# A change to a kernel

A Trainium2 kernel in raw Bass for eight cores. Each change is traced through the code before it is run; then its result is given, and at the end why.

## The reference

~~~python
import numpy as np
import jax
import jax.numpy as jnp
def _softmax(x, axis=-1):
    return jax.nn.softmax(x, axis=axis)
def _gelu(x):
    return jax.nn.gelu(x, approximate=True)
def _silu(x):
    return jax.nn.silu(x)
def _sigmoid(x):
    return jax.nn.sigmoid(x)
def _layernorm(x, axis=-1, eps=1e-5):
    m = jnp.mean(x, axis=axis, keepdims=True)
    v = jnp.var(x, axis=axis, keepdims=True)
    return (x - m) / jnp.sqrt(v + eps)
def _scatter_add(tgt, idx, src, axis=0):
    return tgt.at[idx].add(src)
def _segment_sum(src, seg, n):
    return jax.ops.segment_sum(src, seg, n)
kernel_name = 'mk_recurrent_d1_jaxref_1024_3e0338'
def setup_inputs(seed: int = 0):
    np.random.seed(seed)
    _w = jnp.asarray
    def _L0_attn_setup():
        import jax, jax.numpy as jnp
        import numpy as np
        B, S, D = (8, 2048, 1024)
        key = jax.random.key(seed)
        k1, k2, k3, k4 = jax.random.split(key, 4)
        return {'hidden_states': jax.random.normal(k1, (B, S, D), dtype=jnp.float32), 'w_dec_attn': jax.random.normal(k2, (D, D), dtype=jnp.float32), 'w_out': jax.random.normal(k3, (D, 2 * D), dtype=jnp.float32) * 0.02, 'b_out': jnp.zeros((D,), dtype=jnp.float32)}
    _L0_attn_in = _L0_attn_setup()
    def _L0_ffn_setup():
        import jax, jax.numpy as jnp
        import numpy as np
        HIDDEN = 1024
        INTER = 4096
        N_EXPERTS = 8
        TOP_K = 2
        INIT_STD = 0.02
        key = jax.random.key(seed)
        ks = jax.random.split(key, 6)
        x = jax.random.normal(ks[0], (2, 1024, HIDDEN), dtype=jnp.float32)
        Wg = jax.random.normal(ks[1], (N_EXPERTS, HIDDEN), dtype=jnp.float32) * INIT_STD
        W1 = jax.random.normal(ks[2], (N_EXPERTS, HIDDEN, INTER), dtype=jnp.float32) * INIT_STD
        b1 = jnp.zeros((N_EXPERTS, INTER), dtype=jnp.float32)
        W2 = jax.random.normal(ks[3], (N_EXPERTS, INTER, HIDDEN), dtype=jnp.float32) * INIT_STD
        b2 = jnp.zeros((N_EXPERTS, HIDDEN), dtype=jnp.float32)
        return {'x': x, 'Wg': Wg, 'W1': W1, 'b1': b1, 'W2': W2, 'b2': b2}
    _L0_ffn_in = _L0_ffn_setup()
    _d = {
        "L0_attn_hidden_states": _L0_attn_in["hidden_states"],
        "L0_attn_w_dec_attn": _L0_attn_in["w_dec_attn"],
        "L0_attn_w_out": _L0_attn_in["w_out"],
        "L0_attn_b_out": _L0_attn_in["b_out"],
        "L0_ffn_Wg": _L0_ffn_in["Wg"],
        "L0_ffn_W1": _L0_ffn_in["W1"],
        "L0_ffn_b1": _L0_ffn_in["b1"],
        "L0_ffn_W2": _L0_ffn_in["W2"],
        "L0_ffn_b2": _L0_ffn_in["b2"],
    }
    _x0 = _d["L0_attn_hidden_states"]
    _d["L0_attn_hidden_states"] = jax.random.normal(jax.random.fold_in(jax.random.key(seed), 1), (2, 8192, 1024), dtype=_x0.dtype)
    del _x0
    return _d
def reference(L0_attn_hidden_states, L0_attn_w_dec_attn, L0_attn_w_out, L0_attn_b_out, L0_ffn_Wg, L0_ffn_W1, L0_ffn_b1, L0_ffn_W2, L0_ffn_b2):
    def _L0_attn_ref(hidden_states, w_dec_attn, w_out, b_out):
        import jax, jax.numpy as jnp
        import numpy as np
        B, S, D = (8, 2048, 1024)
        b, s, d = hidden_states.shape
        q = hidden_states @ w_dec_attn
        scores = jnp.einsum('bid,bjd->bij', q, hidden_states)
        i_idx = jnp.arange(s)[:, None]
        j_idx = jnp.arange(s)[None, :]
        mask = j_idx < i_idx
        mask = mask.at[0, 0].set(True)
        attn = jax.nn.softmax(jnp.where(mask, scores, -jnp.inf), axis=-1)
        context = jnp.einsum('bij,bjd->bid', attn, hidden_states)
        combined = jnp.concatenate([hidden_states, context], axis=-1)
        out = jnp.tanh(combined @ w_out.T + b_out)
        return out
    def _L0_ffn_ref(x, Wg, W1, b1, W2, b2):
        import jax, jax.numpy as jnp
        import numpy as np
        HIDDEN = 1024
        INTER = 4096
        N_EXPERTS = 8
        TOP_K = 2
        INIT_STD = 0.02
        orig_shape = x.shape
        xt = x.reshape(-1, HIDDEN)
        T = xt.shape[0]
        logits = xt @ Wg.T
        topk_logits, topk_idx = jax.lax.top_k(logits, TOP_K)
        w = jax.nn.softmax(topk_logits, axis=-1)
        rows = jnp.arange(T)[:, None]
        gates = jnp.zeros((T, N_EXPERTS), xt.dtype).at[rows, topk_idx].add(w)
        h = jnp.einsum('th,ehi->tei', xt, W1) + b1
        h = jax.nn.gelu(h, approximate=False)
        o = jnp.einsum('tei,eih->teh', h, W2) + b2
        y = jnp.einsum('te,teh->th', gates, o)
        return y.reshape(orig_shape)
    x = L0_attn_hidden_states
    xn = _layernorm(x, axis=-1)
    s = _L0_attn_ref(xn, L0_attn_w_dec_attn, L0_attn_w_out, L0_attn_b_out)
    g = _silu(_L0_ffn_ref(xn, L0_ffn_Wg, L0_ffn_W1, L0_ffn_b1, L0_ffn_W2, L0_ffn_b2))
    x = x + s * g
    return x
~~~

## The kernel

This version passes the check below. Parts that the changes do not touch are left out, as marked.

~~~python
from contextlib import ExitStack
import numpy as np
import ml_dtypes
import concourse.bass as bass
import concourse.mybir as mybir
from concourse.bass_utils import run_bass_kernel_spmd
F32 = mybir.dt.float32
BF16 = mybir.dt.bfloat16
I32 = mybir.dt.int32
U8 = mybir.dt.uint8
AF = mybir.ActivationFunctionType
ALU = mybir.AluOpType
AX = mybir.AxisListType
D = 1024
NE = 8
S = 8192
TQ = 2048
# ... lines 18 to 30 stand in the diff
def n_chunks(u):
    c2, qt = UNITS[u]
    return 1 if qt == 2 * c2 else 2
def is_last(u):
    c2, qt = UNITS[u]
    return qt // 2 == c2
def key_tiles(u):
    c2, qt = UNITS[u]
# ... lines 39 to 41 left out
    return [16 + (c2 + 1) * 8 + i for i in range(8) if i * (nun - 2) // 8 == u - PAIR_U0[c2]]
def build_nc():
    nc = bass.Bass("TRN2", target_bir_lowering=False)
    def din(name, shape, dt=F32):
        return nc.dram_tensor(name, shape, dt, kind="ExternalInput").ap()
    def scratch(name, shape, dt=BF16):
        return nc.dram_tensor(name, shape, dt, kind="Internal").ap()
    d_xq, d_xk = din("xq", [TQ, D]), din("xk", [S, D])
# ... lines 50 to 56 stand in the diff
    d_cf = din("cnst_f", [128, 320])
    d_y = nc.dram_tensor("y", [TQ, D], F32, kind="ExternalOutput").ap()
    d_xs, d_os = scratch("x_sorted", [NSLOT, D]), scratch("o_sorted", [NSLOT, D])
    d_xT, d_ctx = scratch("xT_own", [128, NQT * D]), scratch("ctx_own", [TQ, D])
    d_gT = scratch("gates_T", [NE, TQ])
    with ExitStack() as stack:
        e = stack.enter_context
        def sem(name):
            return e(nc.semaphore(name))
        rA = e(nc.sbuf_tensor("rA", [128, 32 * KB], U8))
        rB = e(nc.sbuf_tensor("rB", [128, 32 * KB], U8))
        rC = e(nc.sbuf_tensor("rC", [128, 64 * KB], U8))
        rD = e(nc.sbuf_tensor("rD", [128, 64 * KB], U8))
        idb = e(nc.sbuf_tensor("idb", [128, 128], BF16))
        cb = e(nc.sbuf_tensor("cb", [128, 256], BF16))
        cf = e(nc.sbuf_tensor("cf", [128, 64], F32))
        masks = e(nc.sbuf_tensor("masks_sb", [128, 1024], BF16))
        wgT = e(nc.sbuf_tensor("wgT", [128, 64], BF16))
        stats = e(nc.sbuf_tensor("stats", [128, 64], F32))
# ... lines 76 to 79 left out
        pbuf = e(nc.sbuf_tensor("pbuf", [128, 2 * 1024], BF16))
        ptb = e(nc.sbuf_tensor("ptb", [128, 1024], BF16))
        cnb = e(nc.sbuf_tensor("cnb", [128, 1024], BF16))
        slot1 = e(nc.sbuf_tensor("slot1", [128, 16], I32))
        slot2 = e(nc.sbuf_tensor("slot2", [128, 16], I32))
        widx = e(nc.sbuf_tensor("widx", [128, NB * 16], I32))
# ... lines 86 to 92 stand in the diff
        q_fm = part(rB, 0, 32 * KB, BF16)
        wout = part(rB, 0, 32 * KB, BF16)
        ctx = part(rC, 0, 64 * KB, F32)
# ... lines 96 to 152 stand in the diff
        v_o, v_cT, v_y, v_out = sem("v_o"), sem("v_cT"), sem("v_y"), sem("v_out")
        a_step, a_xn, a_q, a_ge = sem("a_step"), sem("a_xn"), sem("a_q"), sem("a_ge")
        a_e, a_p, a_h, a_ta, a_si = sem("a_e"), sem("a_p"), sem("a_h"), sem("a_ta"), sem("a_si")
        block = e(nc.Block())
# ... lines 157 to 166 stand in the diff
            for i in range(1, 4):
                load_x(i)
            sp.dma_start(out=cb[:, :], in_=d_cb).then_inc(l_c, 16)
            for i in range(2):
                sp.dma_start(out=masks[:, i * 512:(i + 1) * 512], in_=d_mask[i]).then_inc(l_c, 16)
# ... lines 172 to 185 stand in the diff
            sp.dma_start(out=d_xT, in_=xT).then_inc(o_sp, 16)
            sp.wait_ge(v_gT, 1)
            sp.dma_start(out=d_gT, in_=gT_st[0:8, :]).then_inc(o_gT, 16)
            sp.wait_ge(t_q, 32)
            sp.wait_ge(t_lg, 16)
            sp.wait_ge(o_sp, 16)
            for u in range(NU):
                if u == 0:
                    for i in key_tiles(0) + key_tiles(1):
                        load_x(i)
                if u + 2 < NU:
                    for i in key_tiles(u + 2):
                        load_x(i)
                if is_last(u):
                    qt = UNITS[u][1]
                    sp.wait_ge(v_cn, qt + 1)
                    sp.dma_start(out=d_ctx[qt * 128:(qt + 1) * 128, :], in_=cnb[:, :]).then_inc(o_ctx, 16)
            def load_xg(b):
                if b >= 2:
                    sp.wait_ge(t_h, 32 * (b - 1))
# ... lines 206 to 250 stand in the diff
                        out=d_xs, out_offset=bass.IndirectOffsetOnAxis(ap=sl[:, tt:tt + 1], axis=0),
                        in_=xn_tm[:, tt * 1024:(tt + 1) * 1024], in_offset=None,
                        bounds_check=last_slot).then_inc(o_sc, 16)
            g.wait_ge(v_widx, 2)
            g.wait_ge(t_q, 32)
            g.wait_ge(t_lg, 16)
            g.wait_ge(o_sp, 16)
            for b in range(NB):
                if b >= 2:
                    g.wait_ge(a_h, 32 * (b - 1))
                g.indirect_dma_start(
                    out=b1s[:, (b % 2) * 32:(b % 2 + 1) * 32], out_offset=None, in_=d_b1,
# ... lines 263 to 305 stand in the diff
                else:
                    src = ktm[(i - 16) // 4 % 4][:, (i % 4) * 1024:(i % 4 + 1) * 1024]
                bank = TK[i % 2] if i < 24 else psK
                if i >= 24:
                    t.wait_ge(v_xT, i)
                for fc in range(8):
                    x = t.transpose(bank[:, fc * 128:(fc + 1) * 128], src[:, fc * 128:(fc + 1) * 128], idb[:, :])
                x.then_inc(t_xT, 1)
            t.wait_ge(l_c, 6 * 16)
            for i in range(4):
                turn(i)
            t.wait_ge(l_wdec, 8 * 16)
            for n in range(32):
                ts, fcp = divmod(n, 8)
                if fcp == 0:
                    t.wait_ge(v_xT, 4 * ts + 4)
# ... lines 322 to 331 left out
                elif n < 16:
                    if n == 12:
                        t.wait_ge(l_wg, 16)
                    for qt in range(4 * (n - 12), 4 * (n - 12) + 4):
                        t.wait_ge(v_xT, qt + 1)
# ... lines 337 to 341 left out
                elif n == 18:
# ... lines 343 to 345 left out
                    t.matmul(psX[:, 512:640], ones, mask, start=True, stop=True).then_inc(t_rt, 1)
# ... lines 347 to 355 left out
            def scores(u, c):
# ... lines 357 to 359 left out
                if c == 0:
                    t.wait_ge(v_xT, 16 + 8 * (c2 + 1))
# ... lines 362 to 378 left out
            def pv(u):
# ... lines 380 to 392 left out
                x.then_inc(t_pv, 1)
# ... lines 394 to 396 left out
            for u in range(NU):
                new = key_tiles(u - 1) if u else []
                if u + 1 < NU:
                    scores(u + 1, 0)
                turn_p(u)
                for i in new[0:1]:
                    turn(i)
                if u + 1 < NU:
                    scores(u + 1, 1)
                for i in new[1:2]:
                    turn(i)
                pv(u)
                for i in new[2:]:
                    turn(i)
# ... lines 411 to 419 stand in the diff
                    elif m == 0:
# ... lines 421 to 427 stand in the diff
                    t.wait_ge(v_o, b * NTT)
# ... lines 429 to 443 stand in the diff
                            x.then_inc(t_o, 1)
                    if ich % 2 == 1:
# ... lines 446 to 458 stand in the diff
            t.wait_ge(l_wo, 16 * 16)
            t.wait_ge(l_fc, 2 * 16)
            t.wait_ge(l_gT, 16)
            t.wait_ge(v_o, NB * NTT)
            for qt in range(NQT):
                sl = qt % 2
                if qt >= 2:
                    t.wait_ge(a_ta, qt - 1)
                if qt + 1 < NQT:
                    turn_c(qt + 1)
                if qt:
                    t.wait_ge(v_y, 2 * qt - 1)
                for dh in range(2):
                    x = t.matmul(psX[:, dh * 512:(dh + 1) * 512], f_gT[0:8, qt * 128:(qt + 1) * 128],
                                 f_b2[0:8, dh * 512:(dh + 1) * 512], start=True, stop=True)
                x.then_inc(t_yb, 1)
# ... lines 475 to 481 stand in the diff
                                     lhs[:, fc * 128:(fc + 1) * 128],
                                     wout[:, (src * 8 + fc) * 1024 + dh * 512:(src * 8 + fc) * 1024 + (dh + 1) * 512],
                                     start=(src == 0 and fc == 0), stop=False)
                for dh in range(2):
                    x = t.matmul(psS[:, sl * 1024 + dh * 512: sl * 1024 + (dh + 1) * 512], ones[0:1, :],
                                 f_bo[0:1, dh * 512:(dh + 1) * 512], start=False, stop=True)
                x.then_inc(t_out, 1)
        @block.vector
        def _(v):
            steps = [0]
            def step(inst):
                inst.then_inc(v_step, 1)
                steps[0] += 1
# ... lines 495 to 505 stand in the diff
                v.wait_ge(t_xT, i + 1)
                if i < 24:
                    bank = TK[i % 2]
                else:
                    bank = psK
                if i < 16:
                    v.tensor_copy(xT[:, i * 1024:(i + 1) * 1024], bank[:, :]).then_inc(v_xT, 1)
                else:
# ... lines 514 to 520 stand in the diff
                stat(i)
                if i >= 2:
                    evac(i - 2)
            evac(NQT - 2)
            evac(NQT - 1)
            def arr(k):
                return rt[:, k * 128:(k + 1) * 128]
            def te(a):
                return a.rearrange("p (t e) -> p t e", e=8)
            def by_t(a):
                return a.unsqueeze(2).to_broadcast([128, 16, 8])
            L, eq, oh1, L2, oh2, pos, cnt, incl, base = (arr(k) for k in range(9))
            col = rt[:, 1280:1536]
            m1, r1, m2, r2, d12, ex = (col[:, k * 16:(k + 1) * 16] for k in range(6))
# ... lines 535 to 541 stand in the diff
            v.wait_ge(t_lg, 16)
            step(v.tensor_copy(L, psX[:, 0:128]))
            def choose(src, m, r, oh):
                step(v.reduce_max(m, te(src), axis=AX.X))
                step(v.tensor_tensor(te(eq), te(src), by_t(m), ALU.is_ge))
                step(v.tensor_tensor(eq, eq, tie, ALU.mult))
                step(v.reduce_max(r, te(eq), axis=AX.X))
                step(v.tensor_tensor(te(oh), te(eq), by_t(r), ALU.is_equal))
            choose(L, m1, r1, oh1)
            step(v.scalar_tensor_tensor(L2, oh1, -1.0e30, L, ALU.mult, ALU.add))
            choose(L2, m2, r2, oh2)
            v.tensor_tensor(mask_b, oh1, oh2, ALU.add).then_inc(v_mask, 1)
# ... lines 554 to 557 left out
            step(v.tensor_tensor(g2, ex, g1, ALU.mult))
            step(v.tensor_tensor(te(eq), te(oh1), by_t(g1), ALU.mult))
            step(v.tensor_tensor(te(L2), te(oh2), by_t(g2), ALU.mult))
            v.tensor_tensor(gate_b, eq, L2, ALU.add).then_inc(v_gate, 1)
# ... lines 562 to 568 left out
            step(v.tensor_tensor(w3, n_e.to_broadcast([128, 8, NTHR]),
                                 thr.unsqueeze(1).to_broadcast([128, 8, NTHR]), ALU.is_gt))
            step(v.reduce_sum(nblk, w3, axis=AX.X))
            step(v.tensor_tensor_scan(bend, tie[:, 7:8].to_broadcast([128, 8]), nblk, 0.0, ALU.mult, ALU.add))
            step(v.tensor_tensor(bsta, bend, nblk, ALU.subtract))
            step(v.scalar_tensor_tensor(base.rearrange(et, t=16), bsta.unsqueeze(2).to_broadcast([128, 8, 16]),
                                        float(BT), base.rearrange(et, t=16), ALU.mult, ALU.add))
            v.tensor_tensor(te(pos), base.rearrange("p (e t) -> p t e", t=16), te(psX[:, 0:128]),
                            ALU.add).then_inc(v_cnt, 1)
            v.wait_ge(v_cnt, 1)
            for oh, s_f, s_i in ((oh1, s1f, slot1), (oh2, s2f, slot2)):
                step(v.tensor_tensor(eq, oh, pos, ALU.mult))
                step(v.reduce_sum(s_f, te(eq), axis=AX.X))
                v.tensor_copy(s_i[:, :], s_f).then_inc(v_slot, 1)
            w4 = wide[:, 0:8 * NB].rearrange("p (b e) -> p b e", e=8)
            step(v.tensor_tensor(w4, bend.unsqueeze(1).to_broadcast([128, NB, 8]),
# ... lines 585 to 596 stand in the diff
                stat(i)
                if i >= 18:
                    evac(i - 2)
            evac(22)
            evac(23)
            def softmax(u):
                c2, qt = UNITS[u]
                k = qt * 8 + c2
                sc = psS[:, (u % 2) * 1024:(u % 2) * 1024 + 512 * n_chunks(u)]
                v.wait_ge(t_s, u + 1)
                if is_last(u):
                    dg = sc[:, 512 * (n_chunks(u) - 1):512 * n_chunks(u)]
                    step(v.tensor_tensor(dg, dg, masks[:, 0:512] if qt == 0 else masks[:, 512:1024], ALU.add))
# ... lines 610 to 613 left out
                else:
                    v.scalar_tensor_tensor(nm[:, k:k + 1], mx, -1.0, nm[:, k - 1:k], ALU.mult, ALU.min).then_inc(v_nm, 1)
            def rescale(u):
# ... lines 617 to 619 left out
                v.wait_ge(t_pv, u + 1)
                if c2 == 0:
                    if qt == 4:
                        v.wait_ge(t_q, 32)
                    elif qt == 8:
                        v.wait_ge(o_sc, 32 * 16)
                    v.tensor_copy(c_t, psX[:, :]).then_inc(v_cx, 1)
                else:
                    v.scalar_tensor_tensor(c_t, c_t, alpha[:, k:k + 1], psX[:, :], ALU.mult, ALU.add).then_inc(v_cx, 1)
                if is_last(u):
                    step(v.tensor_tensor_scan(lsum[:, 0:c2 + 1], alpha[:, qt * 8:k + 1], rsum[:, qt * 8:k + 1], 0.0,
                                              ALU.mult, ALU.add))
                    step(v.reciprocal(lsum[:, 8:9], lsum[:, c2:c2 + 1]))
# ... lines 633 to 640 stand in the diff
            for u in range(NU):
                new = key_tiles(u - 1) if u else []
                for i in new[0:1]:
                    evac(i)
                if u + 1 < NU:
# ... lines 646 to 653 left out
            for b in range(NB):
                for k in range(NTT):
                    n = b * NTT + k
                    if k < NTT - 1:
# ... lines 658 to 666 stand in the diff
                if qt >= 2:
                    v.wait_ge(t_out, qt - 1)
                else:
                    v.wait_ge(t_w, NB * 16)
# ... lines 671 to 692 stand in the diff
            def step(inst):
                inst.then_inc(a_step, 1)
                steps[0] += 1
                s.wait_ge(a_step, steps[0])
            def norm(i):
                so = (i % 4) * 16
                var, neg, nb = stats[:, so + 13:so + 14], stats[:, so + 12:so + 13], stats[:, so + 14:so + 15]
                s.wait_ge(v_var, i + 1)
                step(s.activation(var, var, AF.Ln, bias=eps))
                step(s.activation(var, var, AF.Exp, scale=-0.5))
                step(s.activation(nb, neg, AF.Identity, scale=var))
                if i < 16:
                    dst = xn_tm[:, i * 1024:(i + 1) * 1024]
                else:
                    dst = ktm[(i - 16) // 4 % 4][:, (i % 4) * 1024:(i % 4 + 1) * 1024]
                    if i == 28:
# ... lines 709 to 715 stand in the diff
            for n in range(32):
                ts, fcp = divmod(n, 8)
                if n < 10:
                    norm(6 + n)
                s.wait_ge(t_q, n + 1)
                s.copy(q_fm[:, fcp * 2048 + ts * 512: fcp * 2048 + (ts + 1) * 512],
                       psS[:, (n % 4) * 512:(n % 4 + 1) * 512]).then_inc(a_q, 1)
                if n == 17:
                    s.wait_ge(v_gd, 1)
                    s.activation(rt[:, 1360:1376], rt[:, 1344:1360], AF.Exp).then_inc(a_ge, 1)
                if 22 <= n < 30:
                    norm(16 + n - 22)
            def softmax(u):
# ... lines 729 to 736 left out
                s.activation(pbuf[:, (u % 2) * 1024:(u % 2) * 1024 + w], psS[:, (u % 2) * 1024:(u % 2) * 1024 + w],
                             AF.Exp, bias=nm[:, k:k + 1], accum_out=rsum[:, k:k + 1]).then_inc(a_e, 1)
            def copy_p(u):
                w = 512 * n_chunks(u)
                s.wait_ge(t_p, u + 1)
                if u:
                    s.wait_ge(t_pv, u)
# ... lines 744 to 751 left out
            for b in range(NB):
                s.wait_ge(l_b1[b % 2], 16 * (b // 2 + 1))
                if b:
                    s.wait_ge(t_w, b * 16)
                else:
                    s.wait_ge(v_cn, NQT)
                for ich in range(32):
                    s.wait_ge(t_h, b * 32 + ich + 1)
                    s.activation(h_sb[:, ich * BT:(ich + 1) * BT], HB[ich % 2][:, 0:BT], AF.Gelu,
                                 bias=b1s[:, (b % 2) * 32 + ich:(b % 2) * 32 + ich + 1]).then_inc(a_h, 1)
            s.wait_ge(t_w, NB * 16)
            for qt in range(NQT):
                sl = qt % 2
                s.wait_ge(t_out, qt + 1)
                if qt >= 2:
                    s.wait_ge(v_out, qt - 1)
                s.activation(f_th[sl], psS[:, sl * 1024:(sl + 1) * 1024], AF.Tanh).then_inc(a_ta, 1)
                s.wait_ge(v_y, 2 * qt + 2)
                s.activation(f_sg[sl], f_y[sl], AF.Silu).then_inc(a_si, 1)
    return nc
# ... lines 772 to 783 stand in the diff
    cf[:, 64:192] = (np.arange(128) % 16 != 0)
    cf[:, 192:320] = 8 - np.arange(128) % 8
    shared = {
        "w_dec": arr("L0_attn_w_dec_attn").reshape(8, 128, D),
# ... lines 788 to 797 stand in the diff
        "cnst_bf": np.concatenate([
            np.triu(np.ones((128, 128), dtype=np.float32), k=1),
            np.ones((128, 128), dtype=np.float32)], axis=1).astype(ml_dtypes.bfloat16),
        "cnst_f": cf,
    }
    in_maps = []
    i, j = np.arange(128)[:, None], np.arange(512)[None, :]
    for core in range(8):
        s, m = core // 4, core % 4
        allow = np.broadcast_to(j < m * 128 + i, (2, 128, 512)).copy()
# ... lines 808 to 810 left out
        im["xk"] = np.ascontiguousarray(x[s])
        im["xq"] = np.ascontiguousarray(x[s].reshape(16, 4, 128, D)[:, m]).reshape(TQ, D)
        im["masks"] = np.where(allow, np.float32(0.0), np.float32(NEG)).astype(ml_dtypes.bfloat16)
# ... lines 814 to 827 left out
~~~

## The check

Each version is built for the chip and then run in the instruction-level simulator with its race detector on. The run must end, and the outputs must be finite and agree with the reference within bounds. A version can fail by a data race, a semaphore race, a deadlock, NaN or inf, wrong values, a read of memory that it has not written, or a refusal by the build. The simulator fills memory that was never written with NaN and refuses most reads of bytes that still belong to an earlier tile. The race detector takes semaphore waits and drains, with what follows from them, as order. Queue order serves between TensorE's matmuls and transposes, except in the row-tile case below; on another engine it does not order a compute instruction's write after an earlier compute instruction's read, whatever the distance. It also counts as data races, when nothing orders them, two engines on one PSUM bank and 32-partition quadrant, reads included; two matmuls from different row tiles of one tiling mode into one bank and quadrant; and two Pool instructions in which different Q7 cores both read or both write the same 16 partitions, the cores being counted from each operand's start partition. A wait on an engine's compute instruction covers its earlier compute instructions. Most reads of SBUF or PSUM bytes last written under another tensor's name are refused, padding included.

## Change 1, to the kernel above

~~~diff
--- before.py
+++ after.py
@@ -18,13 +18,13 @@
 NQT = 16
 NEG = -3.0e38
 KB = 1024
-BT = 384
+BT = 256
 NTT = BT // 128
 NB = (2 * TQ - NE) // BT + NE
 NSLOT = NB * BT
 NTHR = -(-TQ // BT)
-RING = 24
 NPC = 32
+NWROW = NE * 16 * 128
 UNITS = [(c2, qt) for c2 in range(8) for qt in range(2 * c2, NQT)]
 NU = len(UNITS)
 PAIR_U0 = [min(u for u in range(NU) if UNITS[u][0] == c) for c in range(8)] + [NU]
@@ -50,7 +50,7 @@
     d_mask = din("masks", [2, 128, 512], BF16)
     d_wdec, d_wout = din("w_dec", [8, 128, D]), din("w_out", [16, 128, D])
     d_bout, d_wg = din("b_out", [1, D]), din("WgT", [128, 64])
-    d_w1, d_w2 = din("W1r", [NE * 16 * 128, 2048]), din("W2r", [NE * 16 * 128, 2048])
+    d_w1, d_w2 = din("W1r", [NWROW + 128, 2048]), din("W2r", [NWROW + 128, 2048])
     d_b1, d_b2 = din("b1r", [NE * 128, 32]), din("b2", [NE, D])
     d_idb = din("ident_bf", [128, 128], BF16)
     d_cb = din("cnst_bf", [128, 256], BF16)
@@ -86,7 +86,6 @@
         b1idx = e(nc.sbuf_tensor("b1idx", [128, NB], I32))
         gw = e(nc.sbuf_tensor("gw", [128, 32], F32))
         b1s = e(nc.sbuf_tensor("b1s", [128, 64], F32))
-        zero = cnb
         def part(r, lo, size, dt):
             return r[:, lo:lo + size].bitcast(dt)
         xT = part(rA, 0, 32 * KB, BF16)
@@ -96,57 +95,60 @@
         wdec = part(rC, 16 * KB, 16 * KB, BF16)
         xn_tm = part(rC, 32 * KB, 32 * KB, BF16)
         h_sb = part(rC, 0, 64 * BT, BF16)
-        xg = [part(rC, 24 * KB + i * 16 * BT, 16 * BT, BF16) for i in range(2)]
-        ost = [part(rC, 36 * KB + i * 2 * KB, 2 * KB, BF16) for i in range(6)]
-        f_x = [part(rC, 48 * KB + i * 4 * KB, 4 * KB, F32) for i in range(2)]
-        f_xT = [part(rC, 56 * KB + i * 2 * KB, 2 * KB, BF16) for i in range(2)]
-        f_ctx = [part(rC, 60 * KB + i * 2 * KB, 2 * KB, BF16) for i in range(2)]
+        xg = [part(rA, 12 * KB, 4 * KB, BF16), part(rC, 16 * KB, 4 * KB, BF16)]
+        ost = [part(rC, 20 * KB + i * 2 * KB, 2 * KB, BF16) for i in range(4)]
         kfm = [part(rD, i * 16 * KB, 8 * KB, BF16) for i in range(4)]
         ktm = [part(rD, i * 16 * KB + 8 * KB, 8 * KB, BF16) for i in range(4)]
         rt = part(rD, 32 * KB, 8 * KB, F32)
         gT_st = part(rD, 56 * KB, 4 * KB, BF16)
-        xst0 = [part(rD, 40 * KB + i * 4 * KB, 4 * KB, F32) for i in range(4)]
-        xst1 = [part(rA, 16 * KB + i * 4 * KB, 4 * KB, F32) for i in range(4)]
-        ring = [part(rA, i * 4 * KB, 4 * KB, BF16) for i in range(8)]
+        xst = [part(rD, 40 * KB + i * 4 * KB, 4 * KB, F32) for i in range(4)]
+        xst += [part(rA, i * 4 * KB, 4 * KB, F32) for i in range(3)]
+        ring = [part(rA, (16 + i * 4) * KB, 4 * KB, BF16) for i in range(4)]
+        ring += [part(rC, (28 + i * 4) * KB, 4 * KB, BF16) for i in range(5)]
         ring += [part(rD, i * 4 * KB, 4 * KB, BF16) for i in range(16)]
-        f_o1 = [part(rA, i * 2 * KB, 2 * KB, BF16) for i in range(2)]
-        f_o2 = [part(rA, 4 * KB + i * 2 * KB, 2 * KB, BF16) for i in range(2)]
-        f_cT = [part(rA, 8 * KB + i * 2 * KB, 2 * KB, BF16) for i in range(2)]
-        f_th = [part(rA, 12 * KB + i * 2 * KB, 2 * KB, BF16) for i in range(2)]
-        f_sg = [part(rA, 16 * KB + i * 2 * KB, 2 * KB, BF16) for i in range(2)]
-        f_y = [part(rA, 20 * KB + i * 4 * KB, 4 * KB, F32) for i in range(2)]
-        f_gT = part(rD, 0, 4 * KB, BF16)
-        f_b2 = part(rD, 4 * KB, 2 * KB, BF16)
-        f_bo = part(rD, 6 * KB, 2 * KB, BF16)
+        ring += [part(rC, (48 + i * 4) * KB, 4 * KB, BF16) for i in range(4)]
+        ring += [part(rA, i * 4 * KB, 4 * KB, BF16) for i in range(3)]
+        f_x = [part(rD, i * 4 * KB, 4 * KB, F32) for i in range(4)]
+        f_xT = [part(rD, (16 + i * 2) * KB, 2 * KB, BF16) for i in range(4)]
+        f_ctx = [part(rA, (16 + i * 2) * KB, 2 * KB, BF16) for i in range(4)]
+        f_cT = [part(rA, (24 + i * 2) * KB, 2 * KB, BF16) for i in range(2)]
+        f_gT = part(rA, 28 * KB, 4 * KB, BF16)
+        f_y = [part(rC, (28 + i * 4) * KB, 4 * KB, F32) for i in range(2)]
+        f_th = [part(rC, (36 + i * 2) * KB, 2 * KB, BF16) for i in range(2)]
+        f_sg = [part(rC, (40 + i * 2) * KB, 2 * KB, BF16) for i in range(2)]
+        f_b2, f_bo = part(rC, 44 * KB, 2 * KB, BF16), part(rC, 46 * KB, 2 * KB, BF16)
+        f_o1 = [part(rD, (28 + i * 2) * KB, 2 * KB, BF16) for i in range(4)]
+        f_o2 = [part(rD, (36 + i * 2) * KB, 2 * KB, BF16) for i in range(4)]
         tri, ones = cb[:, 0:128], cb[:, 128:256]
         eps, mp1 = cf[:, 0:1], cf[:, 2:4]
         pidx, pcol = cf[:, 8:24], cf[:, 1:2]
         thr, bnum = cf[:, 24:24 + NTHR], cf[:, 40:40 + NB]
         cf_r = part(rD, 60 * KB, KB, F32)
         rst, tie = cf_r[:, 0:128], cf_r[:, 128:256]
-        def xst(i):
-            return (xst0 if i < 24 else xst1)[i % 4]
+        def xs_at(i):
+            return (i % 4, i // 4 + 1) if i < 24 else (4 + (i - 24) % 3, (i - 24) // 3 + 1)
         psS = e(nc.psum_tensor("psS", [128, 2048], F32))
         psX = e(nc.psum_tensor("psX", [128, 1024], F32))
         psT = e(nc.psum_tensor("psT", [128, 1024], BF16))
         psK = e(nc.psum_tensor("psK", [128, 1024], BF16))
         TK = [psT, psK]
         HB = [psT[:, :].bitcast(F32), psK[:, :].bitcast(F32)]
-        psO = [psS[:, 0:1024], psS[:, 1024:2048], psX[:, :]]
+        psO = [psS[:, 0:1024], psS[:, 1024:2048]]
         l_c, l_wg, l_wdec = sem("l_c"), sem("l_wg"), sem("l_wdec")
-        l_x = [sem(f"l_x{i}") for i in range(4)]
-        l_w = [sem(f"l_w{i}") for i in range(RING)]
+        l_x = [sem(f"l_x{i}") for i in range(7)]
+        l_w = [sem(f"l_w{i}") for i in range(NPC)]
         l_xg, l_b1 = [sem("l_xg0"), sem("l_xg1")], [sem("l_b10"), sem("l_b11")]
         l_wo, l_fc, l_gT = sem("l_wo"), sem("l_fc"), sem("l_gT")
-        l_f, l_o = [sem("l_f0"), sem("l_f1")], [sem("l_o0"), sem("l_o1")]
-        o_fill, o_sc, o_sp, o_gT, o_ctx = (sem(n) for n in ("o_fill", "o_sc", "o_sp", "o_gT", "o_ctx"))
-        o_os = [sem(f"o_os{i}") for i in range(6)]
-        o_y = [sem("o_y0"), sem("o_y1")]
+        l_f = [sem(f"l_f{i}") for i in range(4)]
+        l_fx, l_o = [sem(f"l_fx{i}") for i in range(4)], [sem(f"l_o{i}") for i in range(4)]
+        o_sc, o_sp, o_gT, o_ctx = (sem(n) for n in ("o_sc", "o_sp", "o_gT", "o_ctx"))
+        o_os = [sem(f"o_os{i}") for i in range(4)]
+        o_y = [sem(f"o_y{i}") for i in range(4)]
         t_xT, t_q, t_lg, t_rt, t_gT = (sem(n) for n in ("t_xT", "t_q", "t_lg", "t_rt", "t_gT"))
         t_s, t_p, t_pv = sem("t_s"), sem("t_p"), sem("t_pv")
         t_h, t_w, t_o = sem("t_h"), sem("t_w"), sem("t_o")
         t_cT, t_out, t_yb = sem("t_cT"), sem("t_out"), sem("t_yb")
-        v_step, v_zero, v_var, v_xT = sem("v_step"), sem("v_zero"), sem("v_var"), sem("v_xT")
+        v_step, v_var, v_xT = sem("v_step"), sem("v_var"), sem("v_xT")
         v_mask, v_gd, v_gate, v_cnt, v_gT, v_slot, v_widx = (
             sem(n) for n in ("v_mask", "v_gd", "v_gate", "v_cnt", "v_gT", "v_slot", "v_widx"))
         v_nm, v_cx, v_cn = sem("v_nm"), sem("v_cx"), sem("v_cn")
@@ -157,10 +159,11 @@
         @block.sync
         def _(sp):
             def load_x(i):
-                if i >= 4:
-                    sp.wait_ge(a_xn, i - 3)
+                sl, turn = xs_at(i)
+                if turn > 1:
+                    sp.wait_ge(a_xn, i - 3 if i < 24 else i - 2)
                 src = d_xq[i * 128:(i + 1) * 128, :] if i < 16 else d_xk[(i - 16) * 128:(i - 15) * 128, :]
-                sp.dma_start(out=xst(i), in_=src).then_inc(l_x[i % 4], 16)
+                sp.dma_start(out=xst[sl], in_=src).then_inc(l_x[sl], 16)
             load_x(0)
             sp.dma_start(out=cf[:, :], in_=d_cf[:, 0:64]).then_inc(l_c, 16)
             sp.dma_start(out=idb[:, :], in_=d_idb).then_inc(l_c, 16)
@@ -172,14 +175,8 @@
             sp.dma_start(out=cf_r, in_=d_cf[:, 64:320]).then_inc(l_c, 16)
             for i in range(4, 16):
                 load_x(i)
-            sp.wait_ge(v_zero, 1)
-            nr = NSLOT // 128
-            xs3 = d_xs.rearrange("(p r) d -> p r d", p=128)
-            for i in range(6):
-                load_x(16 + i)
-                lo, hi = nr * i // 6, nr * (i + 1) // 6
-                sp.dma_start(out=xs3[:, lo:hi, :],
-                             in_=zero[:, :].unsqueeze(1).to_broadcast([128, hi - lo, 1024])).then_inc(o_fill, 16)
+            for i in range(16, 22):
+                load_x(i)
             load_x(22)
             load_x(23)
             sp.wait_ge(v_xT, 16)
@@ -206,45 +203,50 @@
                 sp.dma_start_transpose(out=xg[b % 2].rearrange("p (c n) -> p c n", c=8),
                                        in_=d_xs[b * BT:(b + 1) * BT, :]).then_inc(l_xg[b % 2], 16)
             def load_f(qt):
-                sl = qt % 2
-                sp.dma_start(out=f_x[sl], in_=d_xq[qt * 128:(qt + 1) * 128, :]).then_inc(l_f[sl], 16)
+                sl = qt % 4
                 sp.dma_start(out=f_xT[sl], in_=d_xT[:, qt * 1024:(qt + 1) * 1024]).then_inc(l_f[sl], 16)
                 sp.dma_start(out=f_ctx[sl], in_=d_ctx[qt * 128:(qt + 1) * 128, :]).then_inc(l_f[sl], 16)
-            sp.wait_ge(v_cn, NQT)
+            def load_fx(qt):
+                sp.dma_start(out=f_x[qt % 4], in_=d_xq[qt * 128:(qt + 1) * 128, :]).then_inc(l_fx[qt % 4], 16)
             sp.wait_ge(o_sc, 32 * 16)
             load_xg(0)
+            sp.wait_ge(v_cn, NQT)
             load_xg(1)
             for b in range(NB):
                 if b + 2 < NB:
                     load_xg(b + 2)
-                if b == NB - 2:
+                if b == NB - 1:
+                    sp.wait_ge(t_h, NB * 32)
                     sp.wait_ge(o_ctx, NQT * 16)
-                    load_f(0)
-                    load_f(1)
+                    sp.wait_ge(o_gT, 16)
+                    sp.dma_start(out=f_gT[0:8, :], in_=d_gT).then_inc(l_gT, 16)
+                    for qt in range(4):
+                        load_f(qt)
+                    for qt in range(4):
+                        load_fx(qt)
                 for k in range(NTT):
                     n = b * NTT + k
                     sp.wait_ge(v_o, n + 1)
-                    sp.dma_start(out=d_os[n * 128:(n + 1) * 128, :], in_=ost[n % 6]).then_inc(o_os[n % 6], 16)
-            sp.wait_ge(t_w, NB * 16)
-            sp.wait_ge(o_gT, 16)
-            sp.dma_start(out=f_gT[0:8, :], in_=d_gT).then_inc(l_gT, 16)
+                    sp.dma_start(out=d_os[n * 128:(n + 1) * 128, :], in_=ost[n % 4]).then_inc(o_os[n % 4], 16)
             for qt in range(NQT):
-                sl = qt % 2
+                sl = qt % 4
+                if qt >= 1 and qt + 3 < NQT:
+                    sp.wait_ge(o_y[(qt - 1) % 4], 16 * ((qt - 1) // 4 + 1))
+                    load_fx(qt + 3)
+                if qt + 4 < NQT:
+                    sp.wait_ge(t_out, qt + 1)
+                    load_f(qt + 4)
                 sp.wait_ge(v_out, qt + 1)
                 sp.dma_start(out=d_y[qt * 128:(qt + 1) * 128, :], in_=f_x[sl]).then_inc(o_y[sl], 16)
-                if qt + 2 < NQT:
-                    sp.wait_ge(o_y[sl], 16 * (qt // 2 + 1))
-                    load_f(qt + 2)
-            sp.wait_ge(o_y[0], 16 * 8)
-            sp.wait_ge(o_y[1], 16 * 8)
+            for sl in range(4):
+                sp.wait_ge(o_y[sl], 16 * 4)
         @block.gpsimd
         def _(g):
-            last_slot, last_w, last_b1 = g.to_reg(NSLOT - 1), g.to_reg(NE * 16 * 128 - 1), g.to_reg(NE * 128 - 1)
+            last_slot, last_w, last_b1 = g.to_reg(NSLOT - 1), g.to_reg(NWROW - 1), g.to_reg(NE * 128 - 1)
             g.dma_start(out=wgT[:, :], in_=d_wg).then_inc(l_wg, 16)
             for fc in range(8):
                 g.dma_start(out=wdec[:, fc * 1024:(fc + 1) * 1024], in_=d_wdec[fc]).then_inc(l_wdec, 16)
             g.wait_ge(v_slot, 2)
-            g.wait_ge(o_fill, 6 * 16)
             for tt in range(NQT):
                 for sl in (slot1, slot2):
                     g.indirect_dma_start(
@@ -263,43 +265,48 @@
                     in_offset=bass.IndirectOffsetOnAxis(ap=b1idx[:, b:b + 1], axis=0),
                     bounds_check=last_b1).then_inc(l_b1[b % 2], 16)
                 for k in range(NPC):
-                    n = b * NPC + k
-                    if n == 4:
-                        g.wait_ge(a_xn, 80)
-                        g.wait_ge(t_pv, NU)
-                    if n >= RING:
-                        b0, k0 = divmod(n - RING, NPC)
-                        if k0 < 16:
-                            g.wait_ge(t_h, b0 * 32 + 2 * k0 + 2)
-                        else:
-                            g.wait_ge(t_w, b0 * 16 + k0 - 15)
-                    src = d_w1 if k < 16 else d_w2
+                    if b == 0:
+                        if k == 4:
+                            g.wait_ge(v_cn, 12)
+                        elif k == 9:
+                            g.wait_ge(t_pv, PAIR_U0[7])
+                        elif k == 17:
+                            g.wait_ge(t_pv, NU)
+                        elif k == 25:
+                            g.wait_ge(v_cn, NQT)
+                        elif k == 29:
+                            g.wait_ge(a_xn, 80)
+                    elif k < 16:
+                        g.wait_ge(t_h, (b - 1) * 32 + 2 * k + 2)
+                    else:
+                        g.wait_ge(t_w, (b - 1) * 16 + k - 15)
                     j = b * 16 + k % 16
                     g.indirect_dma_start(
-                        out=ring[n % RING], out_offset=None, in_=src,
+                        out=ring[k], out_offset=None, in_=d_w1 if k < 16 else d_w2,
                         in_offset=bass.IndirectOffsetOnAxis(ap=widx[:, j:j + 1], axis=0),
-                        bounds_check=last_w).then_inc(l_w[n % RING], 16)
+                        bounds_check=last_w, oob_is_err=False).then_inc(l_w[k], 16)
                 if b == 1:
                     for fc in range(16):
                         g.dma_start(out=wout[:, fc * 1024:(fc + 1) * 1024], in_=d_wout[fc]).then_inc(l_wo, 16)
-            g.wait_ge(t_w, NB * 16)
+            g.wait_ge(t_h, NB * 32)
             g.dma_start(out=f_b2[0:8, :], in_=d_b2).then_inc(l_fc, 16)
             g.dma_start(out=f_bo[0:1, :], in_=d_bout).then_inc(l_fc, 16)
-            for i in range(6):
-                g.wait_ge(o_os[i], 16 * (NB * NTT // 6))
+            g.wait_ge(t_w, NB * 16)
+            for i in range(4):
+                g.wait_ge(o_os[i], 16 * len(range(i, NB * NTT, 4)))
             for qt in range(NQT):
-                if qt >= 2:
-                    g.wait_ge(v_y, 2 * (qt - 1))
+                if qt >= 4:
+                    g.wait_ge(v_y, 2 * (qt - 3))
                 for sl, dst in ((slot1, f_o1), (slot2, f_o2)):
                     g.indirect_dma_start(
-                        out=dst[qt % 2], out_offset=None, in_=d_os,
+                        out=dst[qt % 4], out_offset=None, in_=d_os,
                         in_offset=bass.IndirectOffsetOnAxis(ap=sl[:, qt:qt + 1], axis=0),
-                        bounds_check=last_slot).then_inc(l_o[qt % 2], 16)
+                        bounds_check=last_slot).then_inc(l_o[qt % 4], 16)
         @block.tensor
         def _(t):
             def turn(i):
                 t.wait_ge(a_xn, i + 1)
-                if i >= 2:
+                if 2 <= i < 24:
                     t.wait_ge(v_xT, i - 1)
                 if i < 16:
                     src = xn_tm[:, i * 1024:(i + 1) * 1024]
@@ -411,9 +418,9 @@
             for b in range(NB):
                 t.wait_ge(l_xg[b % 2], 16 * (b // 2 + 1))
                 for ich in range(32):
-                    n = b * NPC + ich // 2
+                    n = ich // 2
                     if ich % 2 == 0:
-                        t.wait_ge(l_w[n % RING], 16 * (n // RING + 1))
+                        t.wait_ge(l_w[n], 16 * (b + 1))
                     m = b * 32 + ich
                     if m >= 2:
                         t.wait_ge(a_h, m - 1)
@@ -421,7 +428,7 @@
                         t.wait_ge(a_p, NU)
                     for fc in range(8):
                         x = t.matmul(HB[ich % 2][:, 0:BT],
-                                     ring[n % RING][:, fc * 256 + (ich % 2) * 128: fc * 256 + (ich % 2 + 1) * 128],
+                                     ring[n][:, fc * 256 + (ich % 2) * 128: fc * 256 + (ich % 2 + 1) * 128],
                                      xg[b % 2][:, fc * BT:(fc + 1) * BT], start=(fc == 0), stop=(fc == 7))
                     x.then_inc(t_h, 1)
                 if b:
@@ -429,15 +436,15 @@
                 else:
                     t.wait_ge(v_cx, NU)
                 for ich in range(32):
-                    n = b * NPC + 16 + ich // 2
+                    n = 16 + ich // 2
                     if ich % 2 == 0:
-                        t.wait_ge(l_w[n % RING], 16 * (n // RING + 1))
+                        t.wait_ge(l_w[n], 16 * (b + 1))
                     t.wait_ge(a_h, b * 32 + ich + 1)
                     for k in range(NTT):
                         for dh in range(2):
                             x = t.matmul(psO[k][:, dh * 512:(dh + 1) * 512],
                                          h_sb[:, ich * BT + k * 128: ich * BT + (k + 1) * 128],
-                                         ring[n % RING][:, (ich % 2) * 1024 + dh * 512:
+                                         ring[n][:, (ich % 2) * 1024 + dh * 512:
                                                         (ich % 2) * 1024 + (dh + 1) * 512],
                                          start=(ich == 0), stop=(ich == 31))
                         if ich == 31 and k < NTT - 1:
@@ -446,13 +453,13 @@
                         x.then_inc(t_w, 1)
             def turn_c(qt):
                 sl = qt % 2
-                t.wait_ge(l_f[sl], 48 * (qt // 2 + 1))
+                t.wait_ge(l_f[qt % 4], 32 * (qt // 4 + 1))
                 if qt >= 2:
                     t.wait_ge(v_cT, qt - 1)
                 else:
                     t.wait_ge(a_h, NB * 32)
                 for fc in range(8):
-                    x = t.transpose(TK[sl][:, fc * 128:(fc + 1) * 128], f_ctx[sl][:, fc * 128:(fc + 1) * 128],
+                    x = t.transpose(TK[sl][:, fc * 128:(fc + 1) * 128], f_ctx[qt % 4][:, fc * 128:(fc + 1) * 128],
                                     idb[:, :])
                 x.then_inc(t_cT, 1)
             turn_c(0)
@@ -475,7 +482,7 @@
                 for src in range(2):
                     if src:
                         t.wait_ge(v_cT, qt + 1)
-                    lhs = f_cT[sl] if src else f_xT[sl]
+                    lhs = f_cT[sl] if src else f_xT[qt % 4]
                     for fc in range(8):
                         for dh in range(2):
                             t.matmul(psS[:, sl * 1024 + dh * 512: sl * 1024 + (dh + 1) * 512],
@@ -495,11 +502,12 @@
                 v.wait_ge(v_step, steps[0])
             def stat(i):
                 so = (i % 4) * 16
-                v.wait_ge(l_x[i % 4], 16 * (i // 4 + 1))
+                sl, turn = xs_at(i)
+                v.wait_ge(l_x[sl], 16 * turn)
                 if i >= 4:
                     v.wait_ge(a_xn, i - 3)
-                step(v.bn_stats(stats[:, so:so + 6], xst(i)[:, 0:512]))
-                step(v.bn_stats(stats[:, so + 6:so + 12], xst(i)[:, 512:1024]))
+                step(v.bn_stats(stats[:, so:so + 6], xst[xs_at(i)[0]][:, 0:512]))
+                step(v.bn_stats(stats[:, so + 6:so + 12], xst[xs_at(i)[0]][:, 512:1024]))
                 step(v.bn_aggr(stats[:, so + 12:so + 14], stats[:, so:so + 12]))
                 v.tensor_tensor(stats[:, so + 12:so + 14], stats[:, so + 12:so + 14], mp1, ALU.mult).then_inc(v_var, 1)
             def evac(i):
@@ -514,7 +522,6 @@
                     dst = kfm[(i - 16) // 4 % 4].rearrange("p (c n) -> p c n", c=8)
                     v.tensor_copy(dst[:, :, (i % 4) * 128:(i % 4 + 1) * 128],
                                   bank[:, :].rearrange("p (c n) -> p c n", c=8)).then_inc(v_xT, 1)
-            v.memset(zero[:, :], 0.0).then_inc(v_zero, 1)
             step(v.memset(alpha[:, :], 0.0))
             v.wait_ge(l_c, 6 * 16)
             for i in range(NQT):
@@ -535,7 +542,7 @@
             s1f, s2f = col[:, 96:112], col[:, 112:128]
             nblk, bend, bsta = col[:, 128:136], col[:, 136:144], col[:, 144:152]
             ebf = col[:, 160:160 + NB]
-            wide = rt[:, 1536:1536 + 288]
+            wide = rt[:, 1536:1920]
             mask_b = rt[:, 1920:1984].bitcast(BF16)
             gate_b = rt[:, 1984:2048].bitcast(BF16)
             g1, g2 = gw[:, 0:16], gw[:, 16:32]
@@ -585,12 +592,15 @@
                                  bnum.unsqueeze(2).to_broadcast([128, NB, 8]), ALU.is_le))
             step(v.reduce_sum(ebf, w4, axis=AX.X))
             step(v.tensor_scalar_min(ebf, ebf, 7.0))
+            step(v.scalar_tensor_tensor(col[:, 192:192 + NB], ebf, 128.0, pcol.to_broadcast([128, NB]), ALU.mult, ALU.add))
+            v.tensor_copy(b1idx[:, :], col[:, 192:192 + NB]).then_inc(v_widx, 1)
+            same = col[:, 224:224 + NB - 1]
+            step(v.tensor_tensor(same, ebf[:, 1:NB], ebf[:, 0:NB - 1], ALU.is_equal))
+            step(v.scalar_tensor_tensor(ebf[:, 1:NB], same, 8.0, ebf[:, 1:NB], ALU.mult, ALU.add))
             w5 = wide[:, 0:16 * NB].rearrange("p (b j) -> p b j", j=16)
             step(v.scalar_tensor_tensor(w5, ebf.unsqueeze(2).to_broadcast([128, NB, 16]), 2048.0,
                                         pidx.unsqueeze(1).to_broadcast([128, NB, 16]), ALU.mult, ALU.add))
-            v.tensor_copy(widx[:, :], wide[:, 0:16 * NB]).then_inc(v_widx, 1)
-            step(v.scalar_tensor_tensor(col[:, 192:192 + NB], ebf, 128.0, pcol.to_broadcast([128, NB]), ALU.mult, ALU.add))
-            v.tensor_copy(b1idx[:, :], col[:, 192:192 + NB]).then_inc(v_widx, 1)
+            v.tensor_scalar_min(widx[:, :], wide[:, 0:16 * NB], cf[:, 4:5]).then_inc(v_widx, 1)
             v.wait_ge(t_gT, 1)
             v.tensor_copy(gT_st[0:8, :], psX[0:8, :].bitcast(BF16)).then_inc(v_gT, 1)
             for i in range(16, 24):
@@ -633,8 +643,6 @@
                     v.wait_ge(v_cx, u + 1)
                     if qt:
                         v.wait_ge(o_ctx, 16 * qt)
-                    else:
-                        v.wait_ge(o_fill, 6 * 16)
                     v.tensor_scalar_mul(cnb[:, :], c_t, lsum[:, 8:9]).then_inc(v_cn, 1)
             v.wait_ge(l_c, 6 * 16)
             softmax(0)
@@ -658,9 +666,9 @@
                         v.wait_ge(t_o, b * (NTT - 1) + k + 1)
                     else:
                         v.wait_ge(t_w, (b + 1) * 16)
-                    if n >= 6:
-                        v.wait_ge(o_os[n % 6], 16 * (n // 6))
-                    v.tensor_copy(ost[n % 6], psO[k]).then_inc(v_o, 1)
+                    if n >= 4:
+                        v.wait_ge(o_os[n % 4], 16 * (n // 4))
+                    v.tensor_copy(ost[n % 4], psO[k]).then_inc(v_o, 1)
             def evac_c(qt):
                 sl = qt % 2
                 v.wait_ge(t_cT, qt + 1)
@@ -671,22 +679,22 @@
                 v.tensor_copy(f_cT[sl], TK[sl][:, :]).then_inc(v_cT, 1)
             evac_c(0)
             for qt in range(NQT):
-                sl = qt % 2
+                sl, sf = qt % 2, qt % 4
                 if qt + 1 < NQT:
                     evac_c(qt + 1)
                 v.wait_ge(t_yb, qt + 1)
-                v.wait_ge(l_o[sl], 32 * (qt // 2 + 1))
+                v.wait_ge(l_o[sf], 32 * (qt // 4 + 1))
                 if qt >= 2:
                     v.wait_ge(a_si, qt - 1)
-                v.scalar_tensor_tensor(f_y[sl], f_o1[sl], gw[:, qt:qt + 1], psX[:, :], ALU.mult, ALU.add).then_inc(v_y, 1)
+                v.scalar_tensor_tensor(f_y[sl], f_o1[sf], gw[:, qt:qt + 1], psX[:, :], ALU.mult, ALU.add).then_inc(v_y, 1)
                 v.wait_ge(v_y, 2 * qt + 1)
-                v.scalar_tensor_tensor(f_y[sl], f_o2[sl], gw[:, 16 + qt:17 + qt], f_y[sl],
+                v.scalar_tensor_tensor(f_y[sl], f_o2[sf], gw[:, 16 + qt:17 + qt], f_y[sl],
                                        ALU.mult, ALU.add).then_inc(v_y, 1)
                 v.wait_ge(a_ta, qt + 1)
                 v.wait_ge(a_si, qt + 1)
                 step(v.tensor_tensor(f_th[sl], f_th[sl], f_sg[sl], ALU.mult))
-                v.wait_ge(l_f[sl], 48 * (qt // 2 + 1))
-                v.tensor_tensor(f_x[sl], f_x[sl], f_th[sl], ALU.add).then_inc(v_out, 1)
+                v.wait_ge(l_fx[sf], 16 * (qt // 4 + 1))
+                v.tensor_tensor(f_x[sf], f_x[sf], f_th[sl], ALU.add).then_inc(v_out, 1)
         @block.scalar
         def _(s):
             steps = [0]
@@ -709,7 +717,7 @@
                         s.wait_ge(o_gT, 16)
                     if i >= 48:
                         s.wait_ge(t_pv, PAIR_U0[(i - 16) // 8 - 1])
-                s.activation(dst, xst(i), AF.Identity, scale=var, bias=nb).then_inc(a_xn, 1)
+                s.activation(dst, xst[xs_at(i)[0]], AF.Identity, scale=var, bias=nb).then_inc(a_xn, 1)
             s.wait_ge(l_c, 6 * 16)
             for i in range(6):
                 norm(i)
@@ -772,12 +780,17 @@
 def _host_inputs(inputs):
     def arr(name):
         return np.ascontiguousarray(np.asarray(inputs[name]), dtype=np.float32)
+    def rows(w):
+        out = np.zeros((NWROW + 128, 2048), dtype=np.float32)
+        out[:NWROW] = w.reshape(NWROW, 2048)
+        return out
     x = arr("L0_attn_hidden_states")
     p = np.arange(128, dtype=np.float32)
     cf = np.zeros((128, 320), dtype=np.float32)
     cf[:, 0] = 1e-5
     cf[:, 1] = p
     cf[:, 2:4] = [-1.0, 1.0]
+    cf[:, 4] = NWROW + p
     cf[:, 8:24] = np.arange(16)[None, :] * 128 + p[:, None]
     cf[:, 24:24 + NTHR] = np.arange(NTHR) * BT
     cf[:, 40:40 + NB] = np.arange(NB)
@@ -788,10 +801,8 @@
         "w_out": np.ascontiguousarray(arr("L0_attn_w_out").T).reshape(16, 128, D),
         "b_out": arr("L0_attn_b_out").reshape(1, D),
         "WgT": np.ascontiguousarray(arr("L0_ffn_Wg").T.reshape(8, 128, 8).transpose(1, 0, 2)).reshape(128, 64),
-        "W1r": np.ascontiguousarray(arr("L0_ffn_W1").reshape(8, 8, 128, 16, 256).transpose(0, 3, 2, 1, 4)
-                                    ).reshape(NE * 16 * 128, 2048),
-        "W2r": np.ascontiguousarray(arr("L0_ffn_W2").reshape(8, 16, 2, 128, 1024).transpose(0, 1, 3, 2, 4)
-                                    ).reshape(NE * 16 * 128, 2048),
+        "W1r": rows(arr("L0_ffn_W1").reshape(8, 8, 128, 16, 256).transpose(0, 3, 2, 1, 4)),
+        "W2r": rows(arr("L0_ffn_W2").reshape(8, 16, 2, 128, 1024).transpose(0, 1, 3, 2, 4)),
         "b1r": np.ascontiguousarray(arr("L0_ffn_b1").reshape(8, 32, 128).transpose(0, 2, 1)).reshape(NE * 128, 32),
         "b2": arr("L0_ffn_b2"),
         "ident_bf": np.eye(128, dtype=ml_dtypes.bfloat16),
~~~

### Trace

1. The diff, hunk by hunk.
 - BT 384→256. This gives NTT=2, NB=4088//256+8=23, NSLOT=5888, NTHR=8. RING goes and NWROW=16384 comes.
 - W1r and W2r gain 128 rows.
 - `zero = cnb` is dropped.
 - xg, ost, xst, ring and the f_ buffers are laid out again in rA, rC and rD. psO loses psX.
 - Semaphores: l_x has 7, l_w 32, and l_f, l_fx, l_o, o_os and o_y 4 each. o_fill and v_zero go.
 - sync: load_x uses xs_at, the six fill DMAs into d_xs are removed, and the tail loads are moved.
 - gpsimd: the fill wait is removed, ring waits are new, and gathers skip out-of-range rows.
 - tensor: `2 <= i < 24`, ring[n] with l_w[n], new tail counts.
 - vector: the memset is removed, widx is computed with a skip value, and ost and tail slots become four.
 - scalar: xst is indexed by xs_at.
 - host: padded rows and cf column 4.

2. Constants. bnum is cf[40:63], inside 64 columns. thr is cf[24:32]. w5 takes 16*23=368 of the 384 columns of `wide`, which ends at the start of mask_b (1920). col[192:215] and same=col[224:246] lie inside 256 columns. The ring has 4+5+16+4+3=32 entries, equal to NPC.

3. SBUF space. The four regions take 196608 bytes. The printed small tensors come to 256+512+256+2048+128+256+4096+2048+2048+64+64+1472+92+128+256=13724, so 210332 with lines 76 to 79 unseen. The growth is widx +320 and b1idx +20 bytes. The Trainium skill gives about 208 KiB usable, 212992 bytes. The full total cannot be formed, and the growth is small.

4. xst slots. For i=24, 25, 26 xs_at gives (4,1), (5,1), (6,1) with no a_xn wait. The bytes are rA 0..12 KB, earlier xT. The sync queue has passed `sp.wait_ge(t_q, 32)`, t_lg 16 and o_sp 16, which cover xT's readers. For i=27 it gives (4,2) and waits a_xn 25, so tile 24 has been read. For i=79 it gives (5,19) and waits a_xn 77, so tile 76, the slot's previous tenant, is done. stat waits `16 * turn` on the same slot's semaphore, which agrees.

5. Does the first fill of the ring overwrite live data?
 - ring[0..3], rA 16..32 KB: after t_q, t_lg and o_sp on that queue.
 - ring[4..8], rC 28..48 KB, is ctx tiles 7 to 11. `g.wait_ge(v_cn, 12)` means tiles 0 to 11 are finished; the xn_tm scatters are covered too, since ctx tile 8 waited o_sc.
 - ring[9..16], rD 0..32 KB, is key slots 0 and 1. Pair c2 = 6 uses them last, and t_pv ≥ PAIR_U0[7] ends it.
 - ring[17..24]: t_pv NU. ring[25..28]: v_cn 16. ring[29..31], rA 0..12 KB: a_xn 80.

 Each group waits for its last tenant.

6. Later blocks. For b=1, k=0 the wait is t_h 2, after both half-tiles of ring[0] in block 0. For b=22, k=31 it is t_w 21*16+16=352, the last piece of block 21. The PE waits l_w[n] ≥ 16*(b+1), and each DMA on that semaphore is issued only after the previous one was consumed. No wait can be met by the wrong increment.

7. The skip. `same` adds 8 to ebf where a block has its predecessor's expert. The row becomes at least 16384, is clipped to NWROW+p, and exceeds last_w=16383, so the gather writes nothing and ring[k] keeps that expert's piece. Blocks past the end have ebf=7; they keep whatever expert 7 weights are loaded, or load them. All values stay below 2^24, so fp32 is exact. b1idx is formed before the addition. v_widx reaches 2 only after both copies. Block 0 has no skip, so the ring is written before use.

8. Expert loop memory. h_sb is rC 0..16 KB, xg[1] 16..20 and ost 20..28, none meeting ring[4] at 28 KB. xg[0] is rA 12..16 KB, between ring[31] and ring[0]. load_xg(0) follows o_sc 512; load_xg(1) follows v_cn 16. PSUM: psO[0] is psS banks 0 and 1, psO[1] banks 2 and 3; the evacuation of k=0 follows t_o while the PE writes the other pair. `t.wait_ge(v_o, b * NTT)` guards reuse.

9. Tail. f_x, f_xT, f_ctx, f_cT, f_gT, f_y, f_th, f_sg, f_b2 and f_bo all lie on ring[0..14], W1 pieces that t_h 736 frees. f_o1 and f_o2, rD 28..44 KB, lie on ring[16..19], W2 pieces, and are gathered only after t_w 368. o_os counts for 46 tiles are 12, 12, 11, 11, as `len(range(i, NB * NTT, 4))` gives. For qt=4 the f_o gather waits v_y 2, the reading of tile 0. load_fx(4) at qt=1 waits o_y[0] ≥ 16. load_f(4) at qt=0 waits t_out 1, behind which f_ctx[0] and f_xT[0] have been read. At the end each o_y reaches 64. These close.

10. Deadlock? In iteration b, sync waits t_h 32*(b+1) for load_xg(b+2) before storing block b. The PE reaches that count with xg[b] already loaded, and ost has two blocks of slots. At b=22 the wait t_h 736 precedes only block 22's stores, whose slots were freed by block 20. No cycle appears.

11. What went with the removed fill? Before, six DMAs wrote zeros over every row of d_xs, and scatter waited `o_fill`. Now the only writers of d_xs are the 32 indirect scatters, one row per chosen token-expert pair: 16 tiles * 128 * 2 = 4096 distinct rows. NSLOT is 5888. So 1792 rows of x_sorted, an Internal scratch tensor, have no writer.

12. Are those rows read? `in_=d_xs[b * BT:(b + 1) * BT, :]` for b=0..22 transposes all 5888 rows into xg. Expert segments are rounded up to 256, so partly filled blocks contain unwritten rows, and with fewer than 23 used blocks the trailing ones are wholly unwritten. The count alone guarantees at least 1792 such rows on any routing, in both the pad and tail positions.

13. Could the garbage be harmless? Numerically it stays by token: a bad xg column gives a bad HB column, then a bad h_sb column, then a bad row of psO and d_os. The final gather uses slot1 and slot2, which name written rows only, so y would be clean. That closes wrong values in y. The check, however, refuses a read of unwritten memory and fills such memory with NaN. The containment does not shield the DMA that reads d_xs nor the matmuls that consume xg.

14. Forecast. Ordering, slots, counts and the skip trick hold. The one fault is the removed zero fill: load_xg reads at least 1792 rows of x_sorted that nothing wrote, on every schedule. The read itself is met first; the NaN passing through the expert matmuls is the second possible label for the same fault. What leaves room for a pass is only that the unwritten bytes never reach y.

Verdict before the run: it reads memory that it has not written, or goes out of bounds (chance of passing: 24 in 100).

### Result

The version produced NaN or inf.

~~~text
NonfiniteError: x_sorted has 39936 nan elements, 15.234375%
~~~

## Trying a fix

Steps 11 and 12 found it. A block of `x_sorted` read by `load_xg` has 256 * 1024 = 262144 elements; 39936 of them, 15.234375%, are 39 rows of 1024 that no scatter wrote. All rows need zeros before the scatters, since routing fixes the gaps only at run time.

~~~diff
--- before.py
+++ after.py
@@ -87,4 +87,5 @@
         gw = e(nc.sbuf_tensor("gw", [128, 32], F32))
         b1s = e(nc.sbuf_tensor("b1s", [128, 64], F32))
+        zero = cnb
         def part(r, lo, size, dt):
             return r[:, lo:lo + size].bitcast(dt)
@@ -142,5 +143,5 @@
         l_f = [sem(f"l_f{i}") for i in range(4)]
         l_fx, l_o = [sem(f"l_fx{i}") for i in range(4)], [sem(f"l_o{i}") for i in range(4)]
-        o_sc, o_sp, o_gT, o_ctx = (sem(n) for n in ("o_sc", "o_sp", "o_gT", "o_ctx"))
+        o_fill, o_sc, o_sp, o_gT, o_ctx = (sem(n) for n in ("o_fill", "o_sc", "o_sp", "o_gT", "o_ctx"))
         o_os = [sem(f"o_os{i}") for i in range(4)]
         o_y = [sem(f"o_y{i}") for i in range(4)]
@@ -149,5 +150,5 @@
         t_h, t_w, t_o = sem("t_h"), sem("t_w"), sem("t_o")
         t_cT, t_out, t_yb = sem("t_cT"), sem("t_out"), sem("t_yb")
-        v_step, v_var, v_xT = sem("v_step"), sem("v_var"), sem("v_xT")
+        v_step, v_zero, v_var, v_xT = sem("v_step"), sem("v_zero"), sem("v_var"), sem("v_xT")
         v_mask, v_gd, v_gate, v_cnt, v_gT, v_slot, v_widx = (
             sem(n) for n in ("v_mask", "v_gd", "v_gate", "v_cnt", "v_gT", "v_slot", "v_widx"))
@@ -176,6 +177,12 @@
             for i in range(4, 16):
                 load_x(i)
-            for i in range(16, 22):
-                load_x(i)
+            sp.wait_ge(v_zero, 1)
+            nr = NSLOT // 128
+            xs3 = d_xs.rearrange("(p r) d -> p r d", p=128)
+            for i in range(6):
+                load_x(16 + i)
+                lo, hi = nr * i // 6, nr * (i + 1) // 6
+                sp.dma_start(out=xs3[:, lo:hi, :],
+                             in_=zero[:, :].unsqueeze(1).to_broadcast([128, hi - lo, 1024])).then_inc(o_fill, 16)
             load_x(22)
             load_x(23)
@@ -248,4 +255,5 @@
                 g.dma_start(out=wdec[:, fc * 1024:(fc + 1) * 1024], in_=d_wdec[fc]).then_inc(l_wdec, 16)
             g.wait_ge(v_slot, 2)
+            g.wait_ge(o_fill, 6 * 16)
             for tt in range(NQT):
                 for sl in (slot1, slot2):
@@ -523,4 +531,5 @@
                     v.tensor_copy(dst[:, :, (i % 4) * 128:(i % 4 + 1) * 128],
                                   bank[:, :].rearrange("p (c n) -> p c n", c=8)).then_inc(v_xT, 1)
+            v.memset(zero[:, :], 0.0).then_inc(v_zero, 1)
             step(v.memset(alpha[:, :], 0.0))
             v.wait_ge(l_c, 6 * 16)
@@ -644,4 +653,6 @@
                     if qt:
                         v.wait_ge(o_ctx, 16 * qt)
+                    else:
+                        v.wait_ge(o_fill, 6 * 16)
                     v.tensor_scalar_mul(cnb[:, :], c_t, lsum[:, 8:9]).then_inc(v_cn, 1)
             v.wait_ge(l_c, 6 * 16)
~~~

The six pieces split 46 rows per partition at 7, 15, 23, 30 and 38, so all 5888 rows hold zeros before a scatter starts. `o_fill` reaches 96 before the scatters and before `cnb` is rewritten. The fill adds two semaphores and no SBUF bytes. The remaining risk is a second fault in the new ring, the skipped gathers or the tail, none of which the failed run reached; the recount of their waits shows none. Chance of passing: 88 in 100.

The patched version passed the check.

The pass confirms the cure for the check: every row of `x_sorted` is written before it is read. The patched version was not run on a chip. It gives up the removal of the fill, so the scatters wait for the zeros again; the rest of the change stays. The forecast's "none of which the failed run reached" is not shown: the message names no block, and Pool may issue first ring gathers before `load_xg(0)`.

## Why change 1 failed

The deciding rule is the simulator's NaN in unwritten memory together with its finiteness check, both from the check's description and the message. Before the change, the six copies from `zero` wrote all rows of `d_xs`; `g.wait_ge(o_fill, 6 * 16)` put the scatters after them. By the code the `y` of a chip would not suffer: a stray token keeps to its own column and row, which `slot1` and `slot2` never name. Not run.

On a chip. Only the checker objects to this; by the code and the pages no harm to the result on a chip follows (not run).

The trace in hindsight. The forecast named the right fault and the read that trips. The verdict's label, a read of unwritten memory, is not the reported one, which is NaN or inf. Steps 11 and 12 decided it.

One overclaim is false. Step 12: the count "guarantees at least 1792 such rows on any routing, in both the pad and tail positions". Only the total of 1792 is fixed; expert counts that are all multiples of 256 leave no pad rows, and 23 used blocks leave no tail.

The run settles that the read of `x_sorted` is what trips; step 13's passage of NaN through matmuls and Gelu was not run. The patched version's pass supports steps 4 to 10 in the simulator. Step 3 left its total open on unprinted lines 76 to 79.

To carry over. When a change drops the initial fill of a scratch tensor that is scattered into sparsely, count rows written against rows read by the later dense load; harmless padding in the final output does not make the read of it finite.
